# A change to a kernel

A Trainium2 kernel in raw Bass. Each change is traced through the code before it is run; then its result is given, and at the end why.

## The kernel

This version passes the check below. Parts that the changes do not touch are left out, as marked.

~~~python
from contextlib import ExitStack
import concourse.bass as bass
from concourse import mybir
F32 = mybir.dt.float32
BF16 = mybir.dt.bfloat16
I32 = mybir.dt.int32
U32 = mybir.dt.uint32
F32R = mybir.dt.float32r
ALU = mybir.AluOpType
ACT = mybir.ActivationFunctionType
AX = mybir.AxisListType
P = 128
# ... lines 13 to 24 left out
    def sb(self, name, shape, dt=F32):
        return self.stack.enter_context(self.nc.sbuf_tensor(f"{self.name}_{name}", shape, dt))
    def ps(self, name, shape, dt=F32):
        return self.stack.enter_context(self.nc.psum_tensor(f"{self.name}_{name}", shape, dt))
    def sem(self, name):
        self.used.append(self.nc.alloc_semaphore(f"{self.name}_{name}"))
        return self.used[-1]
    def sems(self, name, n):
        return [self.sem(f"{name}{i}") for i in range(n)]
    def block(self):
        return self.stack.enter_context(self.nc.Block())
class Chain:
    def __init__(self, eng, sem, per_tile=0):
        self.eng, self.sem, self.per_tile, self.base, self.n = eng, sem, per_tile, 0, 0
    def at(self, t):
        self.base, self.n = t * self.per_tile, 0
    def __call__(self, ins):
        self.go(ins)
        self.wait(self.n)
    def go(self, ins):
        self.n += 1
        ins.then_inc(self.sem, 1)
    def wait(self, n):
        self.eng.wait_ge(self.sem, self.base + n)
    def end(self):
        assert self.n == self.per_tile, (self.n, self.per_tile)
def tiles(eng, n, stages, ring=2):
    most = max(lag for lag, _ in stages)
    start = -(-(most + ring) // ring) * ring
    stop = start + max(0, (n - 1 - start) // ring) * ring
    def step(s, r):
        for lag, f in stages:
            if not isinstance(s, int) or 0 <= s - lag < n:
                f(s - lag, (r - lag) % ring)
    for s in range(start):
        step(s, s)
    if stop > start:
        with eng.Fori(start // ring, stop // ring) as i:
            for r in range(ring):
                step(i * ring + r, r)
    for s in range(max(start, stop), n + most):
        step(s, s)
def at_least(eng, sem, t, back, scale=1):
    if not isinstance(t, int) or t - back >= 0:
        eng.wait_ge(sem, (t - back + 1) * scale)
def landed(eng, sems, t, j, ring, back=0):
    if not isinstance(t, int) or t - back * ring >= 0:
        eng.wait_ge(sems[j], (t - j + (1 - back) * ring) * (16 // ring))
def landed_n(eng, sems, t, j, ring, n, back=0):
    if not isinstance(t, int) or t - back * ring >= 0:
        eng.wait_ge(sems[j], (t - j + (1 - back) * ring) * (16 * n // ring))
def pair_landed(eng, sems, t, j, n, back=0):
# ... lines 77 to 79 left out
def layer_norm(v, chain, x, st, mv, rows, waited):
    chain(v.bn_stats(st[0:rows, :], x))
    v.sem_inc(waited, 1)
    chain(v.bn_aggr(mv[0:rows, 0:2], st[0:rows, :]))
    chain(v.tensor_scalar(mv[0:rows, 2:3], mv[0:rows, 1:2], EPS, None, ALU.add))
# ... lines 85 to 87 left out
    g.ident = top.sb("ident", [P, P])
    g.ones = top.sb("ones", [P, P])
    g.onesb = top.sb("onesb", [P, P], BF16)
    g.before = top.sb("before", [P, P])
    g.upto = top.sb("upto", [P, P], BF16)
    g.after = top.sb("after", [P, P])
    g.count = top.sb("count", [P, P])
    g.pidx = top.sb("pidx", [P, 1])
    g.minus_half = top.sb("minus_half", [P, 64])
# ... lines 97 to 119 left out
def index_tables(nc, g, place, recD, recS, edge0, src, dst, attr):
    ET, EP, NH, PAD, ZERO, N = g.ET, g.EP, g.NH, g.PAD, g.ZERO, g.N
    E = src.shape[0]
    FULL = E // ET
# ... lines 124 to 141 left out
        pick = ph.sb("pick", [NH, 2, 2, P])
# ... lines 143 to 145 left out
        earlier = ph.sb("earlier", [P, ET, 2])
        place_f = ph.sb("place_f", [P, 2, ET])
        deg = ph.sb("deg", [P, 2, ET])
        norm = ph.sb("norm", [P, 2, ET])
        psH = ph.ps("psH", [P, 2, 512])
        psL = ph.ps("psL", [P, 4, 512])
        psN = ph.ps("psN", [P, 512])
        keyed, padded, loaded, hot, summed, counted, totals, firsts, based, turned = (
            ph.sem(n) for n in ("keyed", "padded", "loaded", "hot", "summed", "counted", "totals", "firsts", "based", "turned"))
        picked, looked, look_step, degrees, norms, setup = (
            ph.sem(n) for n in ("picked", "looked", "look_step", "degrees", "norms", "setup"))
# ... lines 157 to 249 left out
            def take(t, j):
                at_least(v, looked, t, 0)
                chain.at(t)
                at_least(v, look_step, t, 1, 5)
                chain.go(v.tensor_tensor(prod[:, 0:3, :], psL[:, j, 0:3 * P].rearrange("p (c l) -> p c l", l=P),
                                         is_lo[:, 0, t, :].unsqueeze(1).to_broadcast([P, 3, P]), ALU.mult))
                chain.go(v.tensor_tensor(prod[:, 3:5, :], psL[:, 2 + j, 0:2 * P].rearrange("p (c l) -> p c l", l=P),
                                         is_lo[:, 1, t, :].unsqueeze(1).to_broadcast([P, 2, P]), ALU.mult))
                for n in range(2):
                    chain.go(v.scalar_tensor_tensor(same[:, n, :],
                                                    row[:, n, :].rearrange("p (q t) -> p t q", t=ET)[:, t, :],
                                                    keyf[:, n, bass.ds(t, 1)], g.after[:, :], ALU.is_equal, ALU.mult,
                                                    accum_out=earlier[:, t, n:n + 1]))
                chain.wait(2)
                chain.go(v.tensor_reduce(look[:, t, :], prod[:, :, :], AX.X, ALU.add))
                chain.end()
# ... lines 266 to 287 left out
def gcn_tables(nc, g, top):
    ET, EP = g.ET, g.EP
# ... lines 290 to 300 left out
        parts = ph.sb("parts", [1, 2, EP], F32R)
        turned = ph.sb("turned", [ET, 2, P])
        psT = ph.ps("psT", [P, 512])
        loaded, transposed, copied, stored, rows, step_done, one, scanned, high, split, placed = (
            ph.sem(n) for n in ("loaded", "transposed", "copied", "stored", "rows", "step", "one", "scanned", "high",
                                "split", "placed"))
# ... lines 307 to 360 left out
    D, NT, ET, R = g.D, g.NT, g.ET, 8
    assert NT in (2 * ET - 1, 2 * ET)
    with Phase(nc, "stats") as ph:
        xt = ph.sb("xt", [P, R, D])
        xn = ph.sb("xn", [P, R, D])
        xsq = ph.sb("xsq", [P, R, D])
        st = ph.sb("st", [P, R, 6])
        mv = ph.sb("mv", [P, R, 3])
        rstd = ph.sb("rstd", [P, R])
# ... lines 370 to 374 left out
        loaded, stored = ph.sems("loaded", R), ph.sems("stored", R // 2)
        cleared, stat_step, rooted, normed, squared, summed, all_summed, headed, staged, waited = (
            ph.sem(n) for n in ("cleared", "stat_step", "rooted", "normed", "squared", "summed", "all_summed", "headed",
                                "staged", "waited"))
# ... lines 379 to 401 left out
            def norm(t, j):
                r = node_rows(g, t)
                at_least(v, rooted, t, 0)
                at_least(v, summed, t, R)
                v.tensor_scalar(xn[0:r, j, :], xt[0:r, j, :], mv[0:r, j, 0:1], rstd[0:r, j:j + 1],
                                ALU.subtract, ALU.mult).then_inc(normed, 1)
# ... lines 408 to 457 left out
    D, ET, N, R = g.D, g.ET, g.N, 4
    C = D // P
    with Phase(nc, f"gcn{layer}") as ph:
        wt = ph.sb("wt", [P, C, D])
# ... lines 462 to 468 left out
        bias = ph.sb("bias", [P, D])
# ... lines 470 to 476 left out
        idx = ph.sb("idx", [P, R, 1], I32)
        xt = ph.sb("xt", [P, R, D])
        xn = ph.sb("xn", [P, R, D]) if first else xt
        st = ph.sb("st", [P, R, 6])
        mv = ph.sb("mv", [P, R, 3])
        rstd = ph.sb("rstd", [P, R])
# ... lines 483 to 490 left out
        psS = ph.ps("psS", [P, 512])
# ... lines 492 to 494 left out
        landed_x, stored = ph.sems("gathered", R), ph.sems("stored", R)
        weights, summed, moments, rooted_c, scaled, projected_c, ready, prep, vrow = (
            ph.sem(n) for n in ("weights", "summed", "moments", "rooted_c", "scaled", "projected_c", "ready", "prep", "vrow"))
        staged, stat_step, rooted, normed, aggregated, carried, wstaged, projected, rectified, differed, squared, \
            added = (ph.sem(n) for n in ("staged", "stat_step", "rooted", "normed", "aggregated", "carried", "wstaged",
                                              "projected", "rectified", "differed", "squared", "added"))
        high, low, vparts, w_high = ph.sem("high"), ph.sem("low"), ph.sem("vparts"), ph.sem("w_high")
        zeroed, zero_stored, waited = ph.sem("zeroed"), ph.sem("zero_stored"), ph.sem("waited")
# ... lines 503 to 660 left out
            def norm(s, j):
                at_least(v, rooted, s, 0)
                at_least(v, aggregated, s, R)
                v.tensor_scalar(xn[:, j, :], xt[:, j, :], mv[:, j, 0:1], rstd[:, j:j + 1],
                                ALU.subtract, ALU.mult).then_inc(normed, 1)
# ... lines 666 to 686 left out
def route(nc, g, x, W_router, b_router, probs):
    D, NT, N, R = g.D, g.NT, g.N, 4
    C = D // P
    X = W_router.shape[1]
    TT = probs.shape[1]
# ... lines 692 to 694 left out
        idx = ph.sb("idx", [P, R, 1], I32)
        xt = ph.sb("xt", [P, R, D])
        gt = ph.sb("gt", [P, R, D])
        xn = ph.sb("xn", [P, R, D])
        xT = ph.sb("xT", [P, R, D])
        st = ph.sb("st", [P, R, 6])
        mv = ph.sb("mv", [P, R, 3])
        rstd = ph.sb("rstd", [P, R])
        most = ph.sb("most", [P, TT])
        whole = ph.sb("whole", [P, TT])
        psT = ph.ps("psT", [P, 2, 512])
        psR = ph.ps("psR", [P, 2, 512])
        loaded, gathered, stored, nstored = (ph.sems(n, R) for n in ("loaded", "gathered", "stored", "nstored"))
        weights, staged, mixed, stat_step, rooted, normed, turned, copied, routed, taken, waited = (
            ph.sem(n) for n in ("weights", "staged", "mixed", "stat_step", "rooted", "normed", "turned", "copied",
                                "routed", "taken", "waited"))
# ... lines 711 to 766 left out
            def copy(t, j):
                r = node_rows(g, t)
                at_least(act, normed, t, 0)
                act.dma_start(g.xn[bass.ds(t * P, r), :], xn[0:r, j, :]).then_inc(nstored[j], 16)
                at_least(act, turned, t, 0)
                at_least(act, routed, t, R)
                act.copy(xT[:, j, :], psT[:, j % 2, :]).then_inc(copied, 1)
# ... lines 774 to 781 left out
            def mix(t, j):
                landed(v, loaded, t, j, R)
                landed(v, gathered, t, j, R)
                at_least(v, rooted, t, R)
                v.tensor_tensor(xt[:, j, :], xt[:, j, :], gt[:, j, :], ALU.add).then_inc(mixed, 1)
                at_least(v, mixed, t, 0)
                chain.at(t)
                layer_norm(v, chain, xt[:, j, :], st[:, j, :], mv[:, j, :], P, waited)
                chain.end()
            def norm(t, j):
                at_least(v, rooted, t, 0)
                at_least(v, turned, t, R)
                landed(v, nstored, t, j, R, 1)
                v.tensor_scalar(xn[:, j, :], xt[:, j, :], mv[:, j, 0:1], rstd[:, j:j + 1],
                                ALU.subtract, ALU.mult).then_inc(normed, 1)
            def take(t, j):
                at_least(v, routed, t, 0)
                if isinstance(t, int) and t == 0:
                    v.wait_ge(weights, 32)
                v.tensor_tensor(probs[:, t, :], psR[:, j % 2, 0:X], br[:, :], ALU.add).then_inc(taken, 1)
# ... lines 802 to 813 left out
def choose(nc, g, probs, K, upto_tile, in_tile):
    TT, X = probs.shape[1], probs.shape[2]
    Q = P // X
    J = TT // Q
# ... lines 818 to 820 left out
    with Phase(nc, "choose") as ph:
        turned = ph.sb("turned", [P, J, P])
        count = ph.sb("count", [P, 1])
# ... lines 824 to 830 left out
        both = ph.sb("both", [P, 2])
# ... lines 832 to 835 left out
        rank = ph.sb("rank", [P, TT, X])
# ... lines 837 to 843 left out
        summed, summed_sb, prefixed, marked, marks_pe, marks_sb, stored, final = (
# ... lines 845 to 965 left out
def slot_rows(nc, g, K, upto_tile, in_tile, tile_of, rest, row):
    X, TT = upto_tile.shape[1], upto_tile.shape[2]
    Q = tile_of.shape[1]
    S = K // Q
    with Phase(nc, "slots") as ph:
# ... lines 971 to 975 left out
        begun, found_step = ph.sem("begun"), ph.sem("found_step")
        block = ph.block()
        @block.gpsimd
        def _(pool):
            begin = Chain(pool, begun)
# ... lines 981 to 995 left out
def experts(nc, g, K, tile_of, rest, row, W_up, b_up, W_down, b_down):
    D, R, Q, X = g.D, 4, tile_of.shape[1], tile_of.shape[2]
    C = D // P
    GR = X // W_up.shape[0]
    F = W_up.shape[2]
    S = K // Q
    M = -(-F // P)
    FULL = F // P
# ... lines 1004 to 1014 left out
    with Phase(nc, "experts") as ph:
# ... lines 1016 to 1034 left out
        hid = ph.sb("hid", [P, 4, K])
        hid_hi = ph.sb("hid_hi", [P, M, K], F32R)
        hid_lo = ph.sb("hid_lo", [P, M, K], F32R)
        psT = ph.ps("psT", [P, 2, 512])
        psU = ph.ps("psU", [P, U, 512])
        psO = ph.ps("psO", [P, Q, 512])
# ... lines 1041 to 1043 left out
        staged, located, turned, x_high, x_low, up_high, up_low, dn_high, dn_low, upped, activated = (
            ph.sem(n) for n in ("staged", "located", "turned", "x_high", "x_low", "up_high", "up_low", "dn_high",
                                "dn_low", "upped", "activated"))
        hid_low, downed, out_step, waited = (ph.sem(n) for n in ("hid_low", "downed", "out_step", "waited"))
        block = ph.block()
        @block.sync
        def _(sp):
# ... lines 1051 to 1056 left out
            def load(e, j):
# ... lines 1058 to 1064 left out
                for k in range(B):
# ... lines 1066 to 1068 left out
                    whole = [m for m in batch[k] if m < FULL]
# ... lines 1070 to 1109 left out
        def _(pe):
            def turn(e, j, q):
# ... lines 1112 to 1153 left out
        def _(act):
# ... lines 1155 to 1172 left out
            def activate(e, j):
                for m in range(M):
# ... lines 1175 to 1180 left out
                    act.activation(hid_hi[0:width[m], m, :], psU[0:width[m], m % U, 0:K], ACT.Silu,
                                   bias=bup[0:width[m], bass.ds(e // GR, 1), m])
                    act.activation(hid[0:width[m], n, :], psU[0:width[m], m % U, 0:K], ACT.Silu,
                                   bias=bup[0:width[m], bass.ds(e // GR, 1), m]).then_inc(activated, 1)
# ... lines 1185 to 1241 left out
def attention_scores(nc, g, H, Wqkv, bqkv, score, value):
    D, ET = g.D, g.ET
    C, R, DK = D // P, 2, g.D // H
    with Phase(nc, "score") as ph:
# ... lines 1246 to 1249 left out
        bias = ph.sb("bias", [P, 3, D])
        idx = ph.sb("idx", [P, R, 2], I32)
        xt = ph.sb("xt", [P, R, 2, D])
        xn = ph.sb("xn", [P, R, 2, D])
        x_hi = ph.sb("x_hi", [P, R, 2, D], F32R)
        x_lo = ph.sb("x_lo", [P, R, 2, D], F32R)
        st = ph.sb("st", [P, R, 2, 6])
        mv = ph.sb("mv", [P, R, 2, 2])
        ve = ph.sb("ve", [P, R, 2])
        rstd = ph.sb("rstd", [P, R, 2])
# ... lines 1260 to 1262 left out
        psT = ph.ps("psT", [P, 2, 512])
        psP = ph.ps("psP", [P, 6, 512])
        gathered = ph.sems("gathered", R)
        weights, staged, stat_step, rooted, normed, turned, high, low, projected, score_step, waited = (
            ph.sem(n) for n in ("weights", "staged", "stat_step", "rooted", "normed", "turned", "high", "low",
                                "projected", "score_step", "waited"))
# ... lines 1269 to 1282 left out
        def _(pool):
            pool.wait_ge(edges, 16)
            def gather(t, j):
# ... lines 1286 to 1294 left out
            def root(t, j):
# ... lines 1296 to 1300 left out
        def _(pe):
# ... lines 1302 to 1304 left out
            def turn(t, j):
# ... lines 1306 to 1326 left out
        def _(act):
# ... lines 1328 to 1332 left out
            def heighten(t, j):
                at_least(act, projected, t, 2, 3)
                at_least(act, turned, t, 0, 2)
                act.copy(x_hi[:, j, :, :], psT[:, :, :]).then_inc(high, 1)
            tiles(act, ET, [(0, heighten)], R)
        @block.vector
        def _(v):
            v.wait_ge(weights, 96)
            v.wait_ge(edges, 16)
            for n in range(3):
                v.wait_ge(w_high, n + 1)
                ins = v.tensor_tensor(w_lo[:, n, :, :], raw[:, n * C:(n + 1) * C, :], w_hi[:, n, :, :], ALU.subtract)
# ... lines 1345 to 1347 left out
            def stats(t, j):
# ... lines 1349 to 1353 left out
                for n in range(2):
                    v.sem_inc(waited, 1)
# ... lines 1356 to 1358 left out
            def norm(t, j):
                at_least(v, rooted, t, 0)
                at_least(v, turned, t, R, 2)
                for n in range(2):
                    ins = v.tensor_scalar(xn[:, j, n, :], xt[:, j, n, :], mv[:, j, n, 0:1], rstd[:, j, n:n + 1],
                                          ALU.subtract, ALU.mult)
                ins.then_inc(normed, 1)
            def lower(t, j):
                at_least(v, high, t, 0)
                v.tensor_tensor(x_lo[:, j, :, :], psT[:, :, :], x_hi[:, j, :, :], ALU.subtract).then_inc(low, 1)
            def take(t, j):
                scores.at(t)
                if isinstance(t, int) and t == 0:
                    v.wait_ge(w_low, 1)
                v.wait_ge(projected, 3 * t + 1)
                scores(v.tensor_tensor(q[:, :], psP[:, j * 3, :], bias[:, 0, :], ALU.add))
                v.wait_ge(projected, 3 * t + 2)
                scores(v.tensor_tensor(k[:, :], psP[:, j * 3 + 1, :], bias[:, 1, :], ALU.add))
                scores(v.tensor_tensor(q[:, :], q[:, :], k[:, :], ALU.mult))
                scores(v.tensor_reduce(dots[:, :], q[:, :].rearrange("p (h d) -> p h d", h=H), AX.X, ALU.add))
                scores(v.tensor_scalar(dots[:, :], dots[:, :], float(DK) ** -0.5, None, ALU.mult))
                scores(v.tensor_tensor(score[:, t, :], dots[:, :], g.edgeS[:, t, 4:12], ALU.add))
                v.wait_ge(projected, 3 * t + 3)
                scores(v.tensor_tensor(value[:, t, :], psP[:, j * 3 + 2, :], bias[:, 2, :], ALU.add))
                scores.end()
            tiles(v, ET, [(4, take), (2, lower), (1, norm), (0, stats)], R)
def attention_weights(nc, g, H, score):
    ET, EP = g.ET, g.EP
    G = 4
    BIG = 1e30
    with Phase(nc, "weigh") as ph:
# ... lines 1390 to 1395 left out
        psT = ph.ps("psT", [P, 2, 512])
        psB = ph.ps("psB", [P, 2, 512])
        inverse = ph.sb("inverse", [P, ET * H])
        turned, copied, shifted, raised, step_done, totalled, back, keys = (
            ph.sem(n) for n in ("turned", "copied", "shifted", "raised", "step", "totalled", "back", "keys"))
# ... lines 1401 to 1403 left out
        def _(sp):
            sp.dma_start(key[:, :], g.rowsS.partition_broadcast(H)).then_inc(keys, 16)
        @block.tensor
        def _(pe):
            for k in range(ET // G):
                if k >= 2:
                    pe.wait_ge(copied, k - 1)
                for m in range(G):
                    mm = pe.transpose(psT[0:H, k % 2, m * P:(m + 1) * P], score[:, k * G + m, :], g.ident[:, :])
                mm.then_inc(turned, 1)
# ... lines 1414 to 1419 left out
        def _(act):
            for k in range(ET // G):
                act.wait_ge(turned, k + 1)
                act.copy(a[:, k * 512:(k + 1) * 512], psT[0:H, k % 2, :]).then_inc(copied, 1)
# ... lines 1424 to 1426 left out
        def _(v):
# ... lines 1428 to 1431 left out
            step(v.tensor_tensor(goes_on[:, 1:EP], key[:, 1:EP], key[:, 0:EP - 1], ALU.is_equal))
            step(v.tensor_scalar(bar[:, 0:EP], goes_on[:, :], -1.0, BIG, ALU.add, ALU.mult))
            before, behind = bar[:, 0:EP], bar[:, 1:EP + 1]
            v.wait_ge(copied, ET // G)
            step(v.tensor_tensor_scan(b[:, :], before, a[:, :], -BIG, ALU.add, ALU.max))
            step(v.tensor_tensor_scan(c[:, ::-1], behind[:, ::-1], b[:, ::-1], -BIG, ALU.add, ALU.max))
            step(v.tensor_tensor(a[:, :], a[:, :], c[:, :], ALU.subtract))
            v.sem_inc(shifted, 1)
# ... lines 1440 to 1442 left out
            v.sem_inc(totalled, 1)
# ... lines 1444 to 1446 left out
def attention_rows(nc, g, H, Wo, bo, weight, value):
    D, ET, R = g.D, g.ET, 4
    C = D // P
    with Phase(nc, "mixv") as ph:
        wt = ph.sb("wt", [P, C, D])
# ... lines 1452 to 1456 left out
        bias = ph.sb("bias", [P, D])
# ... lines 1458 to 1465 left out
        stored = ph.sems("stored", R)
        weights, zeroed, zero_stored, weighted, aggregated, carried, projected, biased = (
            ph.sem(n) for n in ("weights", "zeroed", "zero_stored", "weighted", "aggregated", "carried", "projected",
                                "biased"))
        keys, linked, high, low, w_high, w_low = (
            ph.sem(n) for n in ("keys", "linked", "high", "low", "w_high", "w_low"))
# ... lines 1472 to 1475 left out
        def _(sp):
            sp.dma_start(wt[:, :, :], Wo.rearrange("(c p) n -> p c n", p=P)).then_inc(weights, 16)
            sp.dma_start(bias[:, :], bo.partition_broadcast(P)).then_inc(weights, 16)
            sp.dma_start(key[:, 0:ET, :].rearrange("p t l -> p (t l)"), g.rowsS.partition_broadcast(P)).then_inc(keys, 16)
            sp.wait_ge(weights, 32)
            sp.dma_start(g.attn[g.ZERO:g.ZERO + 1, :], bias[0:1, :]).then_inc(zero_stored, 16)
            def store(s, j):
                at_least(sp, biased, s, 0)
                sp.dma_start(g.attn[bass.ds(tile(s) * P, P), :], row[:, j, :]).then_inc(stored[j], 16)
            tiles(sp, ET, [(0, store)], R)
            for j in range(R):
                sp.wait_ge(stored[j], 16 * (ET // R))
# ... lines 1488 to 1492 left out
        def _(pe):
# ... lines 1494 to 1500 left out
            def project(s, j):
                if isinstance(s, int) and s == 0:
# ... lines 1503 to 1512 left out
        def _(act):
            act.wait_ge(weights, 32)
            act.copy(w_hi[:, :, :], wt[:, :, :]).then_inc(w_high, 1)
            def heighten(s, j):
                at_least(act, carried, s, 0, C)
                at_least(act, projected, s, R)
                act.copy(agg_hi[:, j, :, :], agg[:, j, :, :]).then_inc(high, 1)
            tiles(act, ET, [(0, heighten)], R)
        @block.vector
        def _(v):
# ... lines 1523 to 1525 left out
            v.wait_ge(weights, 32)
            v.wait_ge(w_high, 1)
            v.tensor_tensor(w_lo[:, :, :], wt[:, :, :], w_hi[:, :, :], ALU.subtract).then_inc(w_low, 1)
            v.wait_ge(keys, 16)
            def weigh(s, j):
                at_least(v, aggregated, s, R)
                v.tensor_scalar(same[:, j, :], key[:, tile(s), :], g.edgeS[:, tile(s), 0:1], None, ALU.is_equal)
                v.tensor_tensor(wv[:, j, :].rearrange("p (h d) -> p h d", h=H),
                                value[:, tile(s), :].rearrange("p (h d) -> p h d", h=H),
                                weight[:, tile(s), :].unsqueeze(2).to_broadcast([P, H, D // H]), ALU.mult)\
                    .then_inc(weighted, 1)
            def compare(s, j):
                at_least(v, carried, s, R, C)
                v.tensor_scalar(link[:, j, :], key[:, tile(s), :], key[:, tile(s) + 1, 0:1], None, ALU.is_equal)\
                    .then_inc(linked, 1)
            def carry(s, j):
                at_least(v, aggregated, s, 0)
                at_least(v, carried, s, 1, C)
                at_least(v, linked, s, 0)
                at_least(v, low, s, R)
                for h in range(C):
                    of = zero[:, 0:1] if isinstance(s, int) and s == 0 else agg[:, (j - 1) % R, h, 0:1]
                    v.scalar_tensor_tensor(agg[:, j, h, :], link[:, j, :], of, psA[:, j, h * P:(h + 1) * P],
                                           ALU.mult, ALU.add).then_inc(carried, 1)
            def lower(s, j):
                at_least(v, high, s, 0)
                v.tensor_tensor(agg_lo[:, j, :, :], agg[:, j, :, :], agg_hi[:, j, :, :], ALU.subtract).then_inc(low, 1)
            def add_bias(s, j):
                at_least(v, projected, s, 0)
                landed(v, stored, s, j, R, 1)
# ... lines 1556 to 1567 stand in the diff
        w2t = ph.sb("w2t", [P, HC, D])
# ... lines 1569 to 1623 stand in the diff
                sp.dma_start(xt[0:r, j, :], g.x[bass.ds(t * P, r), :]).then_inc(loaded[j], 16)
# ... lines 1625 to 1656 stand in the diff
            def turn(t, j):
# ... lines 1658 to 1779 stand in the diff
    E = src.shape[0]
    g.EP = -(-E // P) * P
    g.ET = g.EP // P
    g.NT = -(-g.N // P)
    g.NH = g.NT + 1
    g.PAD = g.NH * P - 1
    g.ZERO = g.EP
    def scratch(name, shape):
        return nc.dram_tensor(name, shape, F32, kind="Internal").ap()
    g.recD = scratch("recD", [g.EP + 1, 4])
    g.recS = scratch("recS", [g.EP + 1, 12])
    g.rowsD = scratch("rowsD", [2, g.EP])
    g.rowsS = scratch("rowsS", [g.EP])
    g.attn = scratch("attn", [g.EP + 1, g.D])
    g.conv = [scratch(f"conv{n}", [g.EP + 1, g.D]) for n in range(3)]
    g.x = scratch("x1", [g.N, g.D])
    g.xn = scratch("xn", [g.N, g.D])
    g.marks = scratch("marks", [-(-g.NT // 16) * 16 * 32, 2, P])
    with Phase(nc, "all") as top:
        constants(nc, g, top)
        g.node_row = top.sb("node_row", [P, 2, g.NH], I32)
        with Phase(nc, "gnn0") as mid:
            total = mid.sb("total", [P, g.D])
            square = mid.sb("square", [P, g.D])
            with Phase(nc, "records") as sub:
                place = sub.sb("place", [P, 2, g.ET], I32)
# ... lines 1806 to 1815 left out
        X = w["L0_ffn_W_router"].shape[1]
        Q = P // X
        TT = -(-g.NT // (4 * Q)) * 4 * Q
        K = g.N // X
        with Phase(nc, "ffn0") as mid:
            parts = -(-K // P)
            tile_of, rest, row = (mid.sb(n, [P, parts, X]) for n in ("tile_of", "rest", "row"))
# ... lines 1823 to 1838 left out
        cap = -(-g.N * 5 // 16)
        cap = max(1, min(-(-cap // 128) * 128, g.N))
        top_two(nc, g, out, w["L1_ffn_router_w"], w["L1_ffn_w1"], w["L1_ffn_b1"], w["L1_ffn_w2"], w["L1_ffn_b2"], cap)
# ... lines 1842 to 1859 left out
~~~

## The check

Each version is built for the chip and then run in the instruction-level simulator with its race detector on. The run must end, and the outputs must be finite and agree with the reference within bounds. A version can fail by a data race, a semaphore race, a deadlock, NaN or inf, wrong values, a read of memory that it has not written, or a refusal by the build. The simulator fills memory that was never written with NaN and refuses most reads of bytes that still belong to an earlier tile.

## Change 1, to the kernel above

~~~diff
--- before.py
+++ after.py
@@ -1556,12 +1556,13 @@
                 v.tensor_tensor(row[:, j, :], psZ[:, j % 2, :], bias[:, :], ALU.add).then_inc(biased, 1)
             tiles(v, ET, [(5, lower), (6, add_bias), (3, carry), (1, compare), (0, weigh)], R)
 def top_two(nc, g, out, router_w, w1, b1, w2, b2, cap):
-    D, NT, N, R = g.D, g.NT, g.N, 8
+    D, NT, N, R, S = g.D, g.NT, g.N, 16, 4
     C = D // P
     X, F = w1.shape[0], w1.shape[2]
     HID = X * F
     A = HID + X
     HC = HID // P
+    K3 = 3 * X
     assert HC * P == HID and X == 8
     with Phase(nc, "two") as ph:
         wt = ph.sb("wt", [P, C, A])
@@ -1569,55 +1570,62 @@
         w2_hi = ph.sb("w2_hi", [P, HC, D], F32R)
         w2_lo = ph.sb("w2_lo", [P, HC, D], F32R)
         b2t = ph.sb("b2t", [X, D])
-        b1t = ph.sb("b1t", [P, HID])
-        idx = ph.sb("idx", [P, R, 1], I32)
+        b2_hi = ph.sb("b2_hi", [X, D], F32R)
+        b2_lo = ph.sb("b2_lo", [X, D], F32R)
+        b2x = ph.sb("b2x", [K3, D], F32R)
+        b1row = ph.sb("b1row", [1, HID])
+        b1rest = ph.sb("b1rest", [1, HID])
+        b1parts = ph.sb("b1parts", [1, 3, A], BF16)
+        b1x = ph.sb("b1x", [3, A], BF16)
+        afterb = ph.sb("afterb", [P, P], BF16)
+        idx = ph.sb("idx", [P, S, 1], I32)
         xt = ph.sb("xt", [P, R, D])
-        gt = ph.sb("gt", [P, R, D])
-        xn = ph.sb("xn", [P, R, D])
-        xT = ph.sb("xT", [P, R, D])
-        st = ph.sb("st", [P, R, 6])
-        mv = ph.sb("mv", [P, R, 3])
-        rstd = ph.sb("rstd", [P, R])
-        pre = ph.sb("pre", [P, R, HID])
-        hid = ph.sb("hid", [P, R, HID])
-        scaled = ph.sb("scaled", [P, R, A])
-        h_hi = ph.sb("h_hi", [P, R, HC, P], F32R)
-        h_lo = ph.sb("h_lo", [P, R, HC, P], F32R)
-        weightT = ph.sb("weightT", [X, R, P])
-        top8 = ph.sb("top8", [P, R, 8])
-        at8 = ph.sb("at8", [P, R, 8], U32)
-        gap = ph.sb("gap", [P, R, 1])
-        th = ph.sb("th", [P, R, 1])
-        picked = ph.sb("picked", [P, R, 2, X])
-        more = ph.sb("more", [P, R, X])
-        chosen = ph.sb("chosen", [P, R, X], BF16)
-        before = ph.sb("before", [P, R, X], BF16)
-        share = ph.sb("share", [P, R, X])
-        res = ph.sb("res", [P, R, D])
+        xn = ph.sb("xn", [P, S, D])
+        xT = ph.sb("xT", [P, S, D])
+        st = ph.sb("st", [P, S, 6])
+        mv = ph.sb("mv", [P, S, 3])
+        rstd = ph.sb("rstd", [P, S])
+        shift = ph.sb("shift", [P, S])
+        hid = ph.sb("hid", [P, S, HID])
+        scaled = ph.sb("scaled", [P, S, HID + K3])
+        h_hi = ph.sb("h_hi", [P, S, HC, P], F32R)
+        h_lo = ph.sb("h_lo", [P, S, HC, P], F32R)
+        weightT = ph.sb("weightT", [K3, S, P], F32R)
+        top8 = ph.sb("top8", [P, S, 8])
+        at8 = ph.sb("at8", [P, S, 8], U32)
+        gap = ph.sb("gap", [P, S, 1])
+        th = ph.sb("th", [P, S, 1])
+        picked = ph.sb("picked", [P, S, 2, X])
+        more = ph.sb("more", [P, S, X])
+        chosen = ph.sb("chosen", [P, S, X], BF16)
+        share = ph.sb("share", [P, S, X])
+        weight = ph.sb("weight", [P, S, X])
+        res = ph.sb("res", [P, S, D])
         psT = ph.ps("psT", [P, 2, 512])
         psH = ph.ps("psH", [P, 2, 512])
         psR = ph.ps("psR", [P, 512])
         psS = ph.ps("psS", [P, 512])
         psO = ph.ps("psO", [P, 2, 512])
-        loaded, gathered, stored = (ph.sems(n, R) for n in ("loaded", "gathered", "stored"))
-        weights, staged, mixed, stat_step, rooted, normed, turned, copied, hidden, pick_step, bent, curved, ranked = (
-            ph.sem(n) for n in ("weights", "staged", "mixed", "stat_step", "rooted", "normed", "turned", "copied",
+        loaded, gathered = (ph.sems(n, R) for n in ("loaded", "gathered"))
+        stored = ph.sems("stored", S)
+        weights, staged, stat_step, rooted, normed, turned, copied, hidden, pick_step, bent, curved, ranked = (
+            ph.sem(n) for n in ("weights", "staged", "stat_step", "rooted", "normed", "turned", "copied",
                                 "hidden", "pick_step", "bent", "curved", "ranked"))
-        scale_step, scaled_turned, scaled_low, scaled_copied, combined, taken, finished, waited, begun, halved = (
-            ph.sem(n) for n in ("scale_step", "scaled_turned", "scaled_low", "scaled_copied", "combined", "taken", "finished",
-                                "waited", "begun", "halved"))
+        scale_step, scaled_turned, scaled_low, scaled_copied, combined, finished, waited, begun, parts, placed, halved, weight_low, prepared = (
+            ph.sem(n) for n in ("scale_step", "scaled_turned", "scaled_low", "scaled_copied", "combined", "finished",
+                                "waited", "begun", "parts", "placed", "halved", "weight_low", "prepared"))
         block = ph.block()
-        PICK, SCALE = 8, 3
+        PICK, SCALE = 6, 5
         @block.sync
         def _(sp):
+            sp.dma_start(b1row[:, :], b1.rearrange("e f -> (e f)").rearrange("(o n) -> o n", o=1)).then_inc(weights, 16)
+            sp.dma_start(b2t[:, :], b2).then_inc(weights, 16)
+            sp.dma_start(w2t[:, :, :], w2.rearrange("e f h -> (e f) h").rearrange("(k p) h -> p k h", p=P))\
+                .then_inc(weights, 16)
             for c in range(C):
                 sp.dma_start(wt[:, c, 0:HID].rearrange("p (e f) -> p e f", f=F),
                              w1[:, c * P:(c + 1) * P, :].rearrange("e p f -> p e f")).then_inc(weights, 16)
             sp.dma_start(wt[:, :, HID:A], router_w.rearrange("(c p) e -> p c e", p=P)).then_inc(weights, 16)
-            sp.dma_start(w2t[:, :, :], w2.rearrange("e f h -> (e f) h").rearrange("(k p) h -> p k h", p=P))\
-                .then_inc(weights, 16)
-            sp.dma_start(b2t[:, :], b2).then_inc(weights, 16)
-            sp.dma_start(b1t[:, :], b1.rearrange("e f -> (e f)").partition_broadcast(P)).then_inc(weights, 16)
             def load(t, j):
                 r = node_rows(g, t)
                 at_least(sp, finished, t, R)
@@ -1625,32 +1633,31 @@
             def store(t, j):
                 r = node_rows(g, t)
                 at_least(sp, finished, t, 0)
-                sp.dma_start(out[bass.ds(t * P, r), :], res[0:r, j, :]).then_inc(stored[j], 16)
-            tiles(sp, NT, [(8, store), (0, load)], R)
-            for j in range(R):
-                sp.wait_ge(stored[j], 16 * len(range(j, NT, R)))
+                sp.dma_start(out[bass.ds(t * P, r), :], res[0:r, j % S, :]).then_inc(stored[j % S], 16)
+            tiles(sp, NT, [(16, store), (0, load)], R)
+            for j in range(S):
+                sp.wait_ge(stored[j], 16 * len(range(j, NT, S)))
         @block.gpsimd
         def _(pool):
             def gather(t, j):
-                at_least(pool, mixed, t, R)
-                landed(pool, gathered, t, j, R, 1)
-                pool.tensor_copy(idx[:, j, :], g.node_row[:, 0, bass.ds(t, 1)]).then_inc(staged, 1)
+                landed(pool, loaded, t, j, R)
+                at_least(pool, staged, t, S)
+                pool.tensor_copy(idx[:, j % S, :], g.node_row[:, 0, bass.ds(t, 1)]).then_inc(staged, 1)
                 at_least(pool, staged, t, 0)
                 pool.sem_inc(waited, 1)
-                pool.indirect_dma_start(gt[:, j, :], None, g.attn,
-                                        bass.IndirectOffsetOnAxis(ap=idx[:, j, :], axis=0)).then_inc(gathered[j], 16)
-            def mix(t, j):
-                landed(pool, loaded, t, j, R)
-                landed(pool, gathered, t, j, R)
-                pool.tensor_tensor(xt[:, j, :], xt[:, j, :], gt[:, j, :], ALU.add).then_inc(mixed, 1)
+                pool.indirect_dma_start(xt[:, j, :], None, g.attn,
+                                        bass.IndirectOffsetOnAxis(ap=idx[:, j % S, :], axis=0),
+                                        compute_op=ALU.add).then_inc(gathered[j], 16)
             def root(t, j):
                 at_least(pool, stat_step, t, 0, 3)
-                at_least(pool, normed, t, R)
-                pool.tensor_tensor(rstd[:, j:j + 1], mv[:, j, 2:3], g.minus_half[:, 0:1], ALU.pow).then_inc(rooted, 1)
-            def finish(t, j):
-                at_least(pool, taken, t, 0)
-                pool.tensor_tensor(res[:, j, :], res[:, j, :], xt[:, j, :], ALU.add).then_inc(finished, 1)
-            tiles(pool, NT, [(8, finish), (2, root), (0, gather), (1, mix)], R)
+                at_least(pool, normed, t, S)
+                pool.tensor_tensor(rstd[:, j % S:j % S + 1], mv[:, j % S, 2:3], g.minus_half[:, 0:1], ALU.pow)\
+                    .then_inc(rooted, 1)
+                pool.wait_ge(rooted, t * 2 + 1)
+                pool.sem_inc(waited, 1)
+                pool.tensor_scalar(shift[:, j % S:j % S + 1], mv[:, j % S, 0:1], -1.0, rstd[:, j % S:j % S + 1],
+                                   ALU.mult, ALU.mult).then_inc(rooted, 1)
+            tiles(pool, NT, [(4, root), (0, gather)], R)
         @block.tensor
         def _(pe):
             pe.wait_ge(weights, 16 * (C + 4))
@@ -1658,122 +1665,153 @@
                 at_least(pe, normed, t, 0)
                 at_least(pe, copied, t, 2)
                 for c in range(C):
-                    mm = pe.transpose(psT[:, j % 2, c * P:(c + 1) * P], xn[:, j, c * P:(c + 1) * P], g.ident[:, :])
+                    mm = pe.transpose(psT[:, j % 2, c * P:(c + 1) * P], xn[:, j % S, c * P:(c + 1) * P], g.ident[:, :])
                 mm.then_inc(turned, 1)
             def hide(t, j):
                 at_least(pe, copied, t, 0)
                 at_least(pe, pick_step, t, 2, PICK)
+                at_least(pe, curved, t, 2)
+                if isinstance(t, int) and t == 0:
+                    pe.wait_ge(placed, 64)
                 for c in range(C):
-                    mm = pe.matmul(psH[:, j % 2, 0:A], xT[:, j, c * P:(c + 1) * P], wt[:, c, :],
-                                   start=(c == 0), stop=(c == C - 1))
-                mm.then_inc(hidden, 1)
+                    pe.matmul(psH[:, j % 2, 0:A], xT[:, j % S, c * P:(c + 1) * P], wt[:, c, :],
+                              start=(c == 0), stop=False)
+                pe.matmul(psH[:, j % 2, 0:A], g.onesb[0:3, :], b1x[:, :], start=False, stop=True).then_inc(hidden, 1)
             def rank(t, j):
                 at_least(pe, pick_step, t, 0, PICK)
                 at_least(pe, scale_step, t, 1, SCALE)
-                pe.matmul(psR[:, 0:X], g.upto[:, :], chosen[:, j, :], start=True, stop=False)
-                pe.matmul(psR[:, 0:X], g.onesb[:, :], before[:, j, :], start=False, stop=True).then_inc(ranked, 1)
+                first = isinstance(t, int) and t == 0
+                if first:
+                    pe.wait_ge(begun, 1)
+                else:
+                    pe.matmul(psR[:, 0:X], afterb[:, :], chosen[:, (j - 1) % S, :], start=False, stop=False,
+                              skip_group_check=True)
+                pe.matmul(psR[:, 0:X], g.upto[:, :], chosen[:, j % S, :], start=first, stop=True,
+                          skip_group_check=True).then_inc(ranked, 1)
             def turn_scaled(t, j):
                 at_least(pe, scale_step, t, 0, SCALE)
+                at_least(pe, weight_low, t, 0)
                 at_least(pe, scaled_copied, t, 1)
                 at_least(pe, scaled_low, t, 1)
                 for c in range(HC):
-                    pe.transpose(psS[:, c * P:(c + 1) * P], scaled[:, j, c * P:(c + 1) * P], g.ident[:, :])
-                pe.transpose(psS[0:X, HC * P:(HC + 1) * P], scaled[:, j, HID:A], g.ident[:, :]).then_inc(scaled_turned, 1)
+                    pe.transpose(psS[:, c * P:(c + 1) * P], scaled[:, j % S, c * P:(c + 1) * P], g.ident[:, :])
+                pe.transpose(psS[0:K3, HC * P:(HC + 1) * P], scaled[:, j % S, HID:HID + K3], g.ident[:, :])\
+                    .then_inc(scaled_turned, 1)
             def combine(t, j):
                 at_least(pe, scaled_copied, t, 0)
-                at_least(pe, taken, t, 2)
+                at_least(pe, finished, t, 2)
+                at_least(pe, scaled_low, t, 0)
                 if isinstance(t, int) and t == 0:
-                    pe.wait_ge(halved, 2)
-                at_least(pe, scaled_low, t, 0)
+                    pe.wait_ge(halved, 1)
                 for c in range(HC):
-                    pe.matmul(psO[:, j % 2, :], h_hi[:, j, c, :], w2_hi[:, c, :], start=(c == 0), stop=False)
-                    pe.matmul(psO[:, j % 2, :], h_hi[:, j, c, :], w2_lo[:, c, :], start=False, stop=False)
-                    pe.matmul(psO[:, j % 2, :], h_lo[:, j, c, :], w2_hi[:, c, :], start=False, stop=False)
-                pe.matmul(psO[:, j % 2, :], weightT[:, j, :], b2t[:, :], start=False, stop=True).then_inc(combined, 1)
-            tiles(pe, NT, [(4, combine), (3, turn_scaled), (2, rank), (1, hide), (0, turn)], R)
+                    pe.matmul(psO[:, j % 2, :], h_hi[:, j % S, c, :], w2_hi[:, c, :], start=(c == 0), stop=False)
+                    pe.matmul(psO[:, j % 2, :], h_hi[:, j % S, c, :], w2_lo[:, c, :], start=False, stop=False)
+                    pe.matmul(psO[:, j % 2, :], h_lo[:, j % S, c, :], w2_hi[:, c, :], start=False, stop=False)
+                pe.matmul(psO[:, j % 2, :], weightT[:, j % S, :], b2x[:, :], start=False, stop=True).then_inc(combined, 1)
+            tiles(pe, NT, [(10, combine), (6, rank), (4, hide), (2, turn), (8, turn_scaled)], R)
         @block.scalar
         def _(act):
+            act.wait_ge(parts, 2)
+            act.dma_start(b1x[:, :], b1parts[:, :, :]).then_inc(placed, 16)
+            for k, part in enumerate((b2_hi, b2_hi, b2_lo)):
+                act.dma_start(b2x[k * X:(k + 1) * X, :].bitcast(F32), part[:, :].bitcast(F32)).then_inc(placed, 16)
+            def norm(t, j):
+                at_least(act, rooted, t, 0, 2)
+                at_least(act, turned, t, S)
+                act.activation(xn[:, j % S, :], xt[:, j, :], ACT.Identity, bias=shift[:, j % S:j % S + 1],
+                               scale=rstd[:, j % S:j % S + 1]).then_inc(normed, 1)
             def copy(t, j):
                 at_least(act, turned, t, 0)
-                at_least(act, hidden, t, R)
-                act.copy(xT[:, j, :], psT[:, j % 2, :]).then_inc(copied, 1)
+                at_least(act, hidden, t, S)
+                act.copy(xT[:, j % S, :], psT[:, j % 2, :]).then_inc(copied, 1)
+            def curve(t, j):
+                act.wait_ge(pick_step, t * PICK + 3)
+                at_least(act, scale_step, t, S, SCALE)
+                act.activation(hid[:, j % S, :], psH[:, j % 2, 0:HID], ACT.Gelu_apprx_tanh).then_inc(curved, 1)
             def bend(t, j):
-                act.wait_ge(pick_step, t * PICK + 3)
-                act.activation(th[:, j, :], gap[:, j, :], ACT.Tanh, scale=0.5).then_inc(bent, 1)
-                at_least(act, scale_step, t, R, SCALE)
-                act.activation(hid[:, j, :], pre[:, j, :], ACT.Gelu_apprx_tanh).then_inc(curved, 1)
+                at_least(act, pick_step, t, 0, PICK)
+                at_least(act, scale_step, t, S, SCALE)
+                act.activation(th[:, j % S, :], gap[:, j % S, :], ACT.Tanh, scale=0.5).then_inc(bent, 1)
             def copy_scaled(t, j):
                 at_least(act, scaled_turned, t, 0)
-                at_least(act, combined, t, R)
-                act.copy(h_hi[:, j, :, :].rearrange("p c l -> p (c l)"), psS[:, 0:HC * P])
-                act.copy(weightT[:, j, :], psS[0:X, HC * P:(HC + 1) * P]).then_inc(scaled_copied, 1)
-            def take(t, j):
-                at_least(act, combined, t, 0)
-                landed(act, stored, t, j, R, 1)
-                act.copy(res[:, j, :], psO[:, j % 2, :]).then_inc(taken, 1)
-            tiles(act, NT, [(5, take), (3, copy_scaled), (1, bend), (0, copy)], R)
+                at_least(act, combined, t, S)
+                act.copy(h_hi[:, j % S, :, :].rearrange("p c l -> p (c l)"), psS[:, 0:HC * P])
+                act.copy(weightT[:, j % S, :], psS[0:K3, HC * P:(HC + 1) * P]).then_inc(scaled_copied, 1)
+            tiles(act, NT, [(9, copy_scaled), (6, curve), (6, bend), (3, copy), (1, norm)], R)
         @block.vector
         def _(v):
-            begin = Chain(v, begun)
-            begin(v.memset(before[:, 0, :], 0.0))
+            v.tensor_copy(afterb[:, :], g.after[:, :]).then_inc(begun, 1)
+            prep = Chain(v, prepared)
+            prep(v.memset(b1parts[:, :, :], 0.0))
             v.wait_ge(weights, 16 * (C + 4))
-            begin(v.tensor_scalar(w2_hi[:, :, :], w2t[:, :, :], 0.5, None, ALU.mult))
+            prep(v.tensor_copy(b1parts[:, 0, 0:HID], b1row[:, :]))
+            prep(v.tensor_tensor(b1rest[:, :], b1row[:, :], b1parts[:, 0, 0:HID], ALU.subtract))
+            prep(v.tensor_copy(b1parts[:, 1, 0:HID], b1rest[:, :]))
+            prep(v.tensor_tensor(b1parts[:, 2, 0:HID], b1rest[:, :], b1parts[:, 1, 0:HID], ALU.subtract))
+            v.sem_inc(parts, 1)
+            prep(v.tensor_scalar(b2_hi[:, :], b2t[:, :], 0.5, None, ALU.mult))
+            prep(v.scalar_tensor_tensor(b2_lo[:, :], b2t[:, :], 0.5, b2_hi[:, :], ALU.mult, ALU.subtract))
+            v.sem_inc(parts, 1)
+            prep(v.tensor_scalar(w2_hi[:, :, :], w2t[:, :, :], 0.5, None, ALU.mult))
             v.scalar_tensor_tensor(w2_lo[:, :, :], w2t[:, :, :], 0.5, w2_hi[:, :, :], ALU.mult, ALU.subtract)\
                 .then_inc(halved, 1)
-            v.tensor_scalar(b2t[:, :], b2t[:, :], 0.5, None, ALU.mult).then_inc(halved, 1)
             chain = Chain(v, stat_step, 3)
             picks = Chain(v, pick_step, PICK)
             scales = Chain(v, scale_step, SCALE)
             def stats(t, j):
-                at_least(v, rooted, t, R)
-                at_least(v, mixed, t, 0)
+                landed(v, gathered, t, j, R)
+                at_least(v, rooted, t, S, 2)
                 chain.at(t)
-                layer_norm(v, chain, xt[:, j, :], st[:, j, :], mv[:, j, :], P, waited)
+                layer_norm(v, chain, xt[:, j, :], st[:, j % S, :], mv[:, j % S, :], P, waited)
                 chain.end()
-            def norm(t, j):
-                at_least(v, rooted, t, 0)
-                at_least(v, turned, t, R)
-                v.tensor_scalar(xn[:, j, :], xt[:, j, :], mv[:, j, 0:1], rstd[:, j:j + 1],
-                                ALU.subtract, ALU.mult).then_inc(normed, 1)
             def pick(t, j):
                 at_least(v, hidden, t, 0)
-                at_least(v, curved, t, R)
-                at_least(v, ranked, t, 3)
+                at_least(v, bent, t, S)
+                at_least(v, ranked, t, S - 1)
                 v.sem_inc(waited, 1)
                 picks.at(t)
+                k = j % S
                 logit = psH[:, j % 2, HID:A]
-                picks.go(v.max(top8[:, j, :], logit))
-                picks.go(v.tensor_tensor(pre[:, j, :], psH[:, j % 2, 0:HID], b1t[:, :], ALU.add))
-                picks.wait(1)
-                picks.go(v.tensor_tensor(gap[:, j, :], top8[:, j, 0:1], top8[:, j, 1:2], ALU.subtract))
-                picks(v.max_index(at8[:, j, :], top8[:, j, :], logit))
-                picks(v.tensor_tensor(picked[:, j, :, :], g.count[:, 0:X].unsqueeze(1).to_broadcast([P, 2, X]),
-                                      at8[:, j, 0:2].unsqueeze(2).to_broadcast([P, 2, X]), ALU.is_equal))
-                picks.go(v.tensor_tensor(chosen[:, j, :], picked[:, j, 0, :], picked[:, j, 1, :], ALU.add))
-                picks.go(v.tensor_tensor(more[:, j, :], picked[:, j, 0, :], picked[:, j, 1, :], ALU.subtract))
-                picks.wait(6)
-                picks(v.tensor_tensor(before[:, (j + 1) % R, :], before[:, j, :], chosen[:, j, :], ALU.add))
+                picks(v.max(top8[:, k, :], logit))
+                picks.go(v.tensor_tensor(gap[:, k, :], top8[:, k, 0:1], top8[:, k, 1:2], ALU.subtract))
+                picks(v.max_index(at8[:, k, :], top8[:, k, :], logit))
+                picks(v.tensor_tensor(picked[:, k, :, :], g.count[:, 0:X].unsqueeze(1).to_broadcast([P, 2, X]),
+                                      at8[:, k, 0:2].unsqueeze(2).to_broadcast([P, 2, X]), ALU.is_equal))
+                picks.go(v.tensor_tensor(chosen[:, k, :], picked[:, k, 0, :], picked[:, k, 1, :], ALU.add))
+                picks.go(v.tensor_tensor(more[:, k, :], picked[:, k, 0, :], picked[:, k, 1, :], ALU.subtract))
                 picks.end()
             def scale(t, j):
                 at_least(v, bent, t, 0)
-                at_least(v, scaled_turned, t, R)
+                at_least(v, pick_step, t, 0, PICK)
+                at_least(v, scaled_turned, t, S)
                 scales.at(t)
-                scales(v.scalar_tensor_tensor(share[:, j, :], more[:, j, :], th[:, j, :], chosen[:, j, :],
+                k = j % S
+                scales(v.scalar_tensor_tensor(share[:, k, :], more[:, k, :], th[:, k, :], chosen[:, k, :],
                                               ALU.mult, ALU.add))
                 at_least(v, ranked, t, 0)
                 at_least(v, curved, t, 0)
-                scales(v.scalar_tensor_tensor(scaled[:, j, HID:A], psR[:, 0:X], float(cap), share[:, j, :],
+                scales(v.scalar_tensor_tensor(weight[:, k, :], psR[:, 0:X], float(cap), share[:, k, :],
                                               ALU.is_le, ALU.mult))
-                scales(v.tensor_tensor(scaled[:, j, 0:HID].rearrange("p (e f) -> p e f", f=F),
-                                       hid[:, j, :].rearrange("p (e f) -> p e f", f=F),
-                                       scaled[:, j, HID:A].unsqueeze(2).to_broadcast([P, X, F]), ALU.mult))
+                whole = scaled[:, k, HID:HID + X]
+                scales.go(v.tensor_copy(scaled[:, k, HID:HID + X].bitcast(F32R), weight[:, k, :]))
+                scales.go(v.tensor_copy(scaled[:, k, HID + 2 * X:HID + K3].bitcast(F32R), weight[:, k, :]))
+                scales.go(v.tensor_tensor(scaled[:, k, 0:HID].rearrange("p (e f) -> p e f", f=F),
+                                          hid[:, k, :].rearrange("p (e f) -> p e f", f=F),
+                                          weight[:, k, :].unsqueeze(2).to_broadcast([P, X, F]), ALU.mult))
                 scales.end()
+                v.wait_ge(scale_step, t * SCALE + 3)
+                v.tensor_tensor(scaled[:, k, HID + X:HID + 2 * X], weight[:, k, :], whole, ALU.subtract)\
+                    .then_inc(weight_low, 1)
             def lower(t, j):
                 at_least(v, scaled_copied, t, 0)
-                at_least(v, combined, t, R)
-                v.tensor_tensor(h_lo[:, j, :, :].rearrange("p c l -> p (c l)"), psS[:, 0:HC * P],
-                                h_hi[:, j, :, :].rearrange("p c l -> p (c l)"), ALU.subtract).then_inc(scaled_low, 1)
-            tiles(v, NT, [(5, lower), (4, scale), (3, pick), (1, norm), (0, stats)], R)
+                at_least(v, combined, t, S)
+                v.tensor_tensor(h_lo[:, j % S, :, :].rearrange("p c l -> p (c l)"), psS[:, 0:HC * P],
+                                h_hi[:, j % S, :, :].rearrange("p c l -> p (c l)"), ALU.subtract).then_inc(scaled_low, 1)
+            def finish(t, j):
+                at_least(v, combined, t, 0)
+                landed(v, stored, t, j % S, S, 1)
+                v.tensor_tensor(res[:, j % S, :], psO[:, j % 2, :], xt[:, j, :], ALU.add).then_inc(finished, 1)
+            tiles(v, NT, [(11, finish), (7, scale), (9, lower), (5, pick), (0, stats)], R)
 def program(nc, x, src, dst, edge_attr_8, out, **w):
     g = Shared()
     g.N, g.D = x.shape
~~~

### Trace

1. Hunks, in order.
- Header: `R` 8→16, `S = 4`, `K3 = 24`.
- Buffers: `xt` keeps R slots, the rest S; `gt`, `pre`, `before`, `b1t` go; `b2_hi/lo`, `b2x`, `b1row`, `b1rest`, `b1parts`, `b1x`, `afterb`, `shift`, `weight` come. `stored` has S sems; new `parts`, `placed`, `weight_low`, `prepared`. `PICK, SCALE = 6, 5`.
- SP: weight loads reordered, store lag 16, slots `j % S`.
- Pool: gather accumulates into `xt`; `root` also writes `shift`; `mix`, `finish` go.
- PE: bias matmul in `hide`; `psR` accumulates across tiles; 24-column transpose; `b2x` matmul.
- ACT: four DMAs on `placed`; `norm`, `curve`, `bend`; `take` goes.
- DVE: prep chain; `pick`, `scale`, `finish` rewritten.

2. Counts. `weights`: 3 + C + 1 DMAs = `16 * (C + 4)`, waited in full. `pick`: six increments. `scale`: two calls plus three `go` = 5. `placed`: 4 × 16 = 64, met in `hide(0)`, which at step 4 precedes `combine(0)` at step 10 on PE, so `b2x` is covered too. `halved` has one increment and one wait for 1; `w2_hi` finished under `prep` earlier. `parts`: two `sem_inc` after waited `prep` steps, ACT waits for 2. All agree.

3. Is there a wait cycle? Per-engine step s: PE combine(s-10), rank(s-6), hide(s-4), turn(s-2), turn_scaled(s-8); ACT copy_scaled(s-9), curve(s-6), bend(s-6), copy(s-3), norm(s-1); DVE finish(s-11), scale(s-7), lower(s-9), pick(s-5), stats(s); Pool root(s-4), gather(s).
In engine steps for tile t: `hide(t)` (PE t+4) needs curve(t-2) (ACT t+4), which needs pick(t-2) (DVE t+3), which needs hide(t-2) (PE t+2). `norm(t)` (ACT t+1) needs root(t) (Pool t+4), which follows gather(t+3), needing load(t+3) and so finish(t-13). ACT t+4 also holds copy_scaled(t-5), needing turn_scaled(t-5) at PE t+3. `turn_scaled(t)` (PE t+8) needs copy_scaled(t-1) and lower(t-1), both at step t+8 and placed ahead of anything that waits on PE t+8. SP load(t) follows store(t-16), needing finish(t-16) at DVE t-5, which follows stats(t-6). Every edge goes to an earlier or harmless step: no cycle.

4. `idx` reuse. Before: `landed(pool, gathered, t, j, R, 1)` made the rewrite of `idx[:, j]` wait for the gather that last read that slot. Now `idx` has 4 slots and the line is `at_least(pool, staged, t, S)`. For t = 4 that is `staged >= 1`: the copy for tile 0 finished, nothing about the indirect DMA of tile 0, which reads `idx[:, 0, :]`. Does another wait in Pool's stream cover it? Pool step 4 runs root(0) before gather(4): `at_least(pool, stat_step, t, 0, 3)` gives `stat_step >= 3`. stats(0) opens with `landed(v, gathered, t, j, R)` = `gathered[0] >= (0 - 0 + 16) * 1 = 16`. So gather(0) completed before the copy of tile 4. In general root(t-4) directly precedes gather(t), for t = 20 as for the last tile. The lag of 4 equals S and closes it.

5. `xt` accumulate. The Trainium skill, "DMA: Bandwidth & Descriptors", allows accumulation only on the GpSimd path and demands a wait on the earlier DMA: `landed(pool, loaded, t, j, R)` supplies it (t = 17, j = 1: `loaded[1] >= 32`). The load waits `finished` of t-16, after stats(t-16) on DVE and, through turn→hide→…→combine, after ACT `norm(t-16)`. On the last tile load writes only `0:r` rows; with NT > 16 the other rows hold tile t-16's finite data, and their counts come last in `psR`. The value of NT is not printed; no line of `top_two` clears these rows otherwise.

6. `st`, `mv`, `rstd`, `shift`. stats(t) waits `rooted >= (t-3)*2`, both root(t-4) instructions, the only readers of `mv` outside `stats` now. root(t) waits `normed` of t-4, the reader of `rstd` and `shift`. Between the two Pool instructions stands `pool.wait_ge(rooted, t * 2 + 1)`. ACT norm waits `rooted >= 2(t+1)`, and `turned` of t-4 for `xn`.

7. `psH` bank, ACT against DVE. curve(t) waits `pick_step >= 6t + 3`: `max` (1) and `max_index` (3), the two DVE readers of `logit`, are done. `hide(t)` waits pick(t-2) and `curved` t-2. pick(t+1) uses the other bank. No two engines share a bank at once.

8. pick buffers, slot k. `gap`: bend(t-4) via `bent`. `picked`, `top8`: bend(t-4) waited for all six picks of t-4. `chosen[k]`: `ranked >= t-2` covers rank(t-3), which reads tile t-4's `chosen` as its predecessor. `more`, `chosen` read by scale(t-4): done at DVE step t+3, its first instruction waited by `scales(...)`; pick(t) is step t+5. `th`, `hid`: `scale_step` of t-4. In scale, `weight[k]` was last read by the `weight_low` instruction of t-4, which `turn_scaled(t-4)` waited for, and scale(t) waits `scaled_turned` t-4.

9. `psR`. rank(0) has `start=True`; later matmuls add. The Trainium skill, "PSUM — Partial Sum Buffer", says the written bits stay until another first matmul on that bank, the last flag has no effect, and a synchronised read mid-group is allowed. No other matmul writes `psR`. rank(t) waits all five `scale_step` increments of scale(t-1); scale(t) waits `ranked` t. Value: upto·c0, then after·c0 + upto·c1, and so on; correct if `after` and `upto` are complementary. The constants are in omitted lines; `is_le cap` with `upto` suggests an inclusive count, and `after` as the "earlier" mask in `take` fits the strict complement. `afterb` is ordered by `begun`.

10. Numerics. `b1parts` holds three bf16 parts, columns HID:A zero from the memset; ones[0:3]ᵀ·b1x adds b1 to the hidden columns and nothing to the logits. Weight columns are hi, lo, hi against `b2x` rows hi, hi, lo: the three leading products, halved as `share = chosen + more·th` needs. `v.wait_ge(scale_step, t * SCALE + 3)` covers the hi copy that `whole` reads. norm computes x·rstd − mean·rstd.

11. `psS`, `psO`, `res`. The transpose into `psS[0:24]` stays in its 128 columns. lower waits `scaled_copied`; turn_scaled waits both readers. combine(t) waits finish(t-2). finish(t = 5, slot 1): `stored[1] >= (5 - 1) * 4 = 16`, store(1). Inside the loop t and `j % S` agree since R is a multiple of S. Does store(t-4) issue in time? It sits at SP step t+12, after load(t+11), which needs finish(t-5) only, so it is reached.

12. Legality. Matmuls: bf16×bf16, F32R×F32R with 24 rows. finish reads one PSUM input. `b1parts` [1,3,A] to `b1x` [3,A] keeps partitions in dim 0; the `b2x` DMAs are bitcast F32 on both sides, so no cast on ACT. `scaled` is written partly through an F32R view and read by an F32 transpose; the Trainium skill does not say how the builder treats that, nor a mixed-dtype group in `psH`. SBUF: D-wide slots fall from 40 to 28. Semaphores rise by 14; the kernel total cannot be formed.

13. Weighing. No printed line yields a race, cycle or wrong value. The riskiest new access is the rewrite of `idx[:, j % S, :]`, closed by root(t-4)'s `at_least(pool, stat_step, t, 0, 3)` ahead of gather(t). Residual risks are builder checks in step 12 and the unseen constants. The version is expected to pass.

Verdict before the run: it passes the check (chance of passing: 66 in 100).

### Result

The version passed the check. It also gave the right result on a Trainium2 chip.

## Why change 1 passed

A near version failed with a data race:

~~~text
PsumBankConflict: PSUM bank conflict (core 0): DVE READ(two_psH) and the earlier Activation READ(two_psH) both use PSUM bank 2, partitions 0-31, and nothing orders them: the earlier instruction is Activation instruction #1899 and engine DVE is only synchronized with Activation instructions through #1895.
Prior Instruction I-23370 : ACT Activation wait:S[two_hidden]>=1 out=[dt.float32@two_hid_set:[[1024, 128], [1, 256]]] in=[dt.float32@two_psH_set:[[1024, 128], [1, 256]], 0, 1, 0] func=ActivationFunctionType.Gelu_apprx_tanh  update:S[two_curved]++1
[cut]
~~~

From that version to this one:

~~~diff
--- before.py
+++ after.py
@@ -1655,4 +1655,5 @@
                     .then_inc(rooted, 1)
                 pool.wait_ge(rooted, t * 2 + 1)
+                pool.sem_inc(waited, 1)
                 pool.tensor_scalar(shift[:, j % S:j % S + 1], mv[:, j % S, 0:1], -1.0, rstd[:, j % S:j % S + 1],
                                    ALU.mult, ALU.mult).then_inc(rooted, 1)
@@ -1725,5 +1726,5 @@
                 act.copy(xT[:, j % S, :], psT[:, j % 2, :]).then_inc(copied, 1)
             def curve(t, j):
-                at_least(act, hidden, t, 0)
+                act.wait_ge(pick_step, t * PICK + 3)
                 at_least(act, scale_step, t, S, SCALE)
                 act.activation(hid[:, j % S, :], psH[:, j % 2, 0:HID], ACT.Gelu_apprx_tanh).then_inc(curved, 1)
@@ -1737,5 +1738,5 @@
                 act.copy(h_hi[:, j % S, :, :].rearrange("p c l -> p (c l)"), psS[:, 0:HC * P])
                 act.copy(weightT[:, j % S, :], psS[0:K3, HC * P:(HC + 1) * P]).then_inc(scaled_copied, 1)
-            tiles(act, NT, [(9, copy_scaled), (6, bend), (5, curve), (3, copy), (1, norm)], R)
+            tiles(act, NT, [(9, copy_scaled), (6, curve), (6, bend), (3, copy), (1, norm)], R)
         @block.vector
         def _(v):
~~~

In the kernel before the change only VectorE read `psH`: `pick` formed `pre`, and Gelu read `pre` from SBUF. The change lets `curve` on ScalarE read `psH[:, j % 2, 0:HID]` while `pick` reads `psH[:, j % 2, HID:A]`, other columns of the same bank.

The deciding rule comes from the Trainium skill, "PSUM — Partial Sum Buffer": two engines on one bank and quadrant collide, read against read and disjoint columns included. The message agrees.

`act.wait_ge(pick_step, t * PICK + 3)` keeps them apart. Increment 1 is `max`, 2 is `gap`, 3 is `max_index`, the last reader of `logit`; for t = 1 the wait is 9. It also implies `hidden`, since `pick` opens with `at_least(v, hidden, t, 0)`. The bank's next user, `hide(t+2)`, waits `at_least(pe, curved, t, 2)`.

The near version had `at_least(act, hidden, t, 0)` there, so both engines were released by the same increment. The message shows exactly that: Gelu `I-23370` waits only `two_hidden>=1`, hence tile 0, and reads 256 columns of `two_psH` in bank 2. The VectorE instruction is cut from the message; it is likely `max` in `pick(0)`. The lag change from `(5, curve)` to `(6, curve)` alters issue order only, and the added `pool.sem_inc(waited, 1)` in `root` is on GpSimd, which touches no PSUM; none of the three edits is run alone.

The trace in hindsight. The forecast was right. Step 7 decided it, quoting the wait the near version lacked.

Step 3: "DVE t-5, which follows stats(t-6)" holds; no cycle appeared.

Step 12 holds in "D-wide slots fall from 40 to 28": before, `xt`, `gt`, `xn`, `xT`, `res` at 8 slots made 40; now 16 + 4 + 4 + 4 = 28, so it stands. "Semaphores rise by 14" also stands: slot semaphores 24 to 36, named ones 23 to 25.

Step 9 rested on left-out lines (the constants `after` and `upto`), and step 5 on a value of NT that is not printed (the tail rows of `xt`). The result settles those and step 12's builder doubts, for these inputs.

To carry over. When a change moves a PSUM read to a second engine, check that a semaphore orders it against every other engine's access to that bank, reads of other columns included. Waiting on the producing matmul alone releases both readers together.
